# A change to a kernel

A Trainium2 kernel in raw Bass. Each change is traced through the code before it is run; then its result is given, and at the end why.

## The inputs

From the reference program:

~~~python
kernel_name = 'mk_gnn_ffn_d4_gnn_r8_af9ec4'
~~~

The reference program's inputs, by name, type and shape:

~~~text
x: float32 [384, 512]
src: int32 [6144]
dst: int32 [6144]
L0_gnn_Wv: float32 [512, 512]
L0_gnn_bv: float32 [512]
L0_gnn_Ww: float32 [1024, 1024]
L0_gnn_bw: float32 [1024]
L0_gnn_Wa: float32 [128, 1]
L0_gnn_ba: float32 [1]
L0_gnn_gamma: float32 [512]
L0_gnn_beta: float32 [512]
L1_gnn_W0: float32 [512, 512]
L1_gnn_b0: float32 [512]
L1_gnn_W1: float32 [512, 512]
L1_gnn_b1: float32 [512]
L1_gnn_W2: float32 [512, 512]
L1_gnn_b2: float32 [512]
L1_gnn_gn_weight: float32 [512]
L1_gnn_gn_bias: float32 [512]
L1_gnn_gn_mean_scale: float32 [512]
L1_ffn_w_up: float32 [256, 512]
L1_ffn_w_down: float32 [512, 256]
L2_gnn_W: float32 [512, 512]
L2_gnn_b: float32 [512]
L2_ffn_w_gating: float32 [512, 6]
L2_ffn_gamma: float32 [512]
L2_ffn_w1: float32 [6, 512, 256]
L2_ffn_w2: float32 [6, 256, 512]
L3_gnn_W_self: float32 [512, 512]
L3_gnn_W_neigh: float32 [512, 512]
L3_gnn_bias: float32 [512]
L3_gnn_gamma: float32 [512]
L3_gnn_beta: float32 [512]
L3_ffn_gate_w: float32 [64, 512]
L3_ffn_gate_b: float32 [64]
L3_ffn_w1: float32 [64, 512, 256]
L3_ffn_w3: float32 [64, 512, 256]
L3_ffn_w2: float32 [64, 256, 512]
~~~

## The kernel

This version passes the check below. Parts that the changes do not touch are left out, as marked.

~~~python
from contextlib import ExitStack
import concourse.bass as bass
from concourse import mybir
N = 384
D = 512
E = 6144
P = 128
NT = N // P
KD = D // P
ET = E // P
H = 8
HD = D // H
HW = 2 * HD
HV = HD + 1
F1 = 256
E2, F2 = 6, 256
E3, F3 = 64, 256
G3, TOPG, K3 = 8, 4, 8
ROUTED_SCALE = 2.5
LN_EPS = 1e-5
EPS = 1e-5
NEG = -3.0e38
NEG_FLOOR = -1.0e37
ROUND = 1.5 * 2.0 ** 23
SLOPE = 0.01
ROW = 2 * D + H
NGF = 15
# ... lines 28 to 35 stand in the diff
NWB, NWT = 11, 6
UPW, WROW = 2048, 3072
TOK = 512
CAP = 64
NOV = 8
OVER = 32
NTILE = E3 // 2 + NOV // 4
NOH = 4
NSM = 3
NXG = 4
f32 = mybir.dt.float32
bf16 = mybir.dt.bfloat16
f16 = mybir.dt.float16
f32r = mybir.dt.float32r
i32 = mybir.dt.int32
u32 = mybir.dt.uint32
SRC_PART = (slice(0, P * (NT - 1)), slice(P * (NT - 1), N))
NORMS = ("1", "3", "5", "6", "6b", "7", "8")
def nth(norm, tiles):
    return NT * NORMS.index(norm) + tiles
ALU = mybir.AluOpType
ACT = mybir.ActivationFunctionType
AX = mybir.AxisListType.X
def build(nc, a, out):
    ctx = ExitStack()
    with ctx:
        def sb(name, cols, dt=f32):
            return ctx.enter_context(nc.sbuf_tensor(name, [P, cols], dt))
        sems = {}
        def S(name):
            if name not in sems:
                sems[name] = ctx.enter_context(nc.semaphore(name))
            return sems[name]
        tab_src = nc.dram_tensor("tab_src", (N, ROW), f32, kind="Internal").ap()
        tab_dst = nc.dram_tensor("tab_dst", (N, ROW), f32, kind="Internal").ap()
        score = nc.dram_tensor("score", (N * N, H), f32, kind="Internal").ap()
        tok_tab = nc.dram_tensor("tok_tab", (TOK, D), f32, kind="Internal").ap()
        slot_tab = nc.dram_tensor("slot_tab", (N * E3, 4), i32, kind="Internal").ap()
        pick_out = nc.dram_tensor("pick_out", (N * K3, D), f32, kind="Internal").ap()
        with nc.sbuf_tensor("R1", [P, 18432], f32) as R1:
            pass
        sb("R1_before_spread", 17280)
        SPREAD = sb("R1_spread", NSM * N, f32r)
        with nc.sbuf_tensor("R2", [P, 18688], f32) as R2:
            pass
        sb("R2_before_results", 4608)
        RESULTS = sb("R2_results", 4 * D, f32r)
        sb("R2_after_results", 18688 - 4608 - 4 * D)
        WK = R1[:, 15360:18432]
        x_s = sb("x_s", NT * D)
        late = [sb(f"late{j}", n) for j, n in enumerate((3328, 3200, 3072))]
# ... lines 87 to 98 left out
        iota_h = sb("iota_h", N, f16)
        iota64 = sb("iota64", E3)
        fall48 = sb("fall48", 48)
        e_i = sb("e_i", 3 * ET, i32)
        e_f = sb("e_f", 4 * ET)
        e_h = sb("e_h", 2 * ET, f16)
        slot0 = sb("slot0", E3 * 4, i32)
        rest_rec = sb("rest_rec", 4, i32)
        most = sb("most", 1, i32)
        rec = sb("rec", NT * K3 * 4, i32)
        sm = sb("sm", 1536)
        smi = sb("smi", 32, u32)
        x3 = x_s[:, :].rearrange("p (t d) -> p t d", t=NT)
        xn3 = xn_s[:, :].rearrange("p (t d) -> p t d", t=NT)
        xT = xT_s[:, :].rearrange("p (k n) -> p k n", k=KD)
        cnt = cnt_s[:, :].rearrange("p (t n) -> p t n", t=NT)
        cntI = cntI_s[:, :].rearrange("p (t n) -> p t n", t=NT)
        src_i, dst_i, row_i = (e_i[:, j * ET:(j + 1) * ET] for j in range(3))
        src_f, dst_f, key_f, dup_f = (e_f[:, j * ET:(j + 1) * ET] for j in range(4))
        src_h, dst_h = e_h[:, 0:ET], e_h[:, ET:2 * ET]
        w_e3 = w_e[:, :].rearrange("p (t h) -> p t h", h=H)
        rec4 = rec[:, :].rearrange("p (t k c) -> p t k c", t=NT, k=K3)
        def r1(o, n, **kw):
            return R1[:, o:o + n]
        Ww = r1(0, 8192).rearrange("p (c n) -> p c n", c=8)
        Wv = r1(8192, 2048).rearrange("p (k n) -> p k n", k=KD)
        dup_s = R2[:, 1024:1536].bitcast(bf16)
        prod = [R2[:, 1536:2560], r1(ROW * NGD, 1024)]
        lsc = prod[0]
        ab = [R2[:, 2560 + ROW * j:2560 + ROW * j + ROW] for j in range(NT)] + [R2[:, 15384 + ROW * j:15384 + ROW * j + ROW] for j in range(NT)]
        oh_pe = R2[:, 5656:6040].bitcast(bf16).rearrange("p (s n) -> p s n", s=2)
        nodes_oh = r1(17464, 768).rearrange("p (s t e) -> p s t e", s=2, t=NT)
        ga = [r1(10240 + ROW * j, ROW) for j in range(7)] + [R2[:, 12288 + ROW * j:12288 + ROW * j + ROW] for j in range(3)]
        ga += [late[0][:, ROW * j:ROW * j + ROW] for j in range(3)] + [late[1][:, ROW * j:ROW * j + ROW] for j in range(2)]
        gd = [r1(ROW * j, ROW) for j in range(NGD)]
        mt = [r1(3072 * j, 3072).rearrange("p (n h) -> p n h", h=H) for j in range(NT)]
        mtf = [r1(3072 * j, 3072) for j in range(NT)]
        half_max = R2[:, 1024:2560]
        pT = [xT_s[:, 512 * j:512 * j + 512] for j in range(3)] + [r1(10240 + 512 * j, 512) for j in range(15)]
        wbuf = [r1(3072 * j, 3072) for j in range(5)] + [R2[:, 7680 + 3072 * j:10752 + 3072 * j] for j in range(3)] + [own[:, 0:3072] for own in late]
        w13 = [w[:, 0:2048].rearrange("p (k n) -> p k n", k=KD) for w in wbuf]
        w2e = [w[:, 2048:3072].rearrange("p (c n) -> p c n", c=2) for w in wbuf]
        L1W = R2[:, 0:6144].rearrange("p (l k n) -> p l k n", l=3, k=KD)
        F2W2 = R2[:, 0:6144].rearrange("p (e c n) -> p e c n", e=E2, c=2)
        F2W1 = R2[:, 6144:12288].rearrange("p (e k n) -> p e k n", e=E2, k=KD)
        L2W = R2[:, 12288:14336].rearrange("p (k n) -> p k n", k=KD)
        L3S = R2[:, 14336:16384].rearrange("p (k n) -> p k n", k=KD)
        L3N = R2[:, 16384:18432].rearrange("p (k n) -> p k n", k=KD)
        gateW = R2[:, 18432:18688].rearrange("p (k n) -> p k n", k=KD)
        B0 = 6144
        V = [R2[:, o:o + H * HV].rearrange("p (h c) -> p h c", c=HV) for o in (B0, B0 + H * HV, B0 + 5120)]
        wu = R2[:, B0 + 1536:B0 + 2560]
        wd = R2[:, B0 + 2560:B0 + 3584]
        bvr = R2[:, B0 + 3584:B0 + 4096]
        g0r = R2[:, B0 + 4096:B0 + 4608]
        b0r = R2[:, B0 + 4608:B0 + 5120]
# ... lines 155 to 160 stand in the diff
        ye = R2[:, 2560:4096].rearrange("p (t d) -> p t d", t=NT)
        yr = R2[:, 4096:5632].rearrange("p (t d) -> p t d", t=NT)
        xws = WK[:, 0:1536].rearrange("p (t d) -> p t d", t=NT)
        gT = WK[:, 1536:3072].rearrange("p (k n) -> p k n", k=KD)
        y6 = R2[:, 12288:13824].rearrange("p (t d) -> p t d", t=NT)
        ye7 = R2[:, 4096:5632].rearrange("p (t d) -> p t d", t=NT)
        hid = [WK[:, 768 * j:768 * j + 768].rearrange("p (c n) -> p c n", c=2) for j in range(2)]
        xg = [R2[:, D * j:D * j + D] for j in range(NXG)]
        xeT = [R2[:, 2048 + D * j:2048 + D * j + D].rearrange("p (k n) -> p k n", k=KD) for j in range(2)]
        act = [R2[:, 3072 + F3 * j:3072 + F3 * j + F3] for j in range(2)]
        hmid = [R2[:, 3584 + F3 * j:3584 + F3 * j + F3] for j in range(2)]
        hT = [R2[:, 4096 + F3 * j:4096 + F3 * j + F3].rearrange("p (c n) -> p c n", c=2) for j in range(2)]
        y_part = [[RESULTS[:, D * (2 * j + c):D * (2 * j + c) + D] for c in range(2)] for j in range(2)]
        spread = [SPREAD[:, N * j:N * j + N] for j in range(NSM)]
        rest_y, rest_oh = R2[:, 4608:5120], R2[:, 5120:5120 + N]
        slot_oh = [R2[:, 16896 + N // 2 * j:16896 + N // 2 * (j + 1)].bitcast(bf16).rearrange("p (t n) -> p t n", t=NT) for j in range(NOH)]
        first_oh = xg[0][:, 0:N].rearrange("p (t n) -> p t n", t=NT)
        b2r, b3r, g3r, be3r = (rows[:, D * j:D * j + D] for j in range(4))
        bcol = [cols[:, KD * j:KD * j + KD] for j in range(7)]
        xq = WK[:, 0:768].bitcast(bf16).rearrange("p (t d) -> p t d", t=NT)
        xqT = WK[:, 768:1536].bitcast(bf16).rearrange("p (k n) -> p k n", k=KD)
        hb = WK[:, 1536:2304].rearrange("p (t f) -> p t f", t=NT)
        hq = WK[:, 2304:2688].bitcast(bf16).rearrange("p (t f) -> p t f", t=NT)
        hqT = WK[:, 2688:3072].bitcast(bf16).rearrange("p (c n) -> p c n", c=2)
        hr, hd = (xT_s[:, 768 * j:768 * j + 768].rearrange("p (t f) -> p t f", t=NT) for j in range(2))
        wuq = wq[:, 0:1024].rearrange("p (k n) -> p k n", k=KD)
        wdq = wq[:, 1024:2048].rearrange("p (c n) -> p c n", c=2)
        wg_s = sb("wg_s", KD * E2)
        wg = wg_s[:, :].rearrange("p (k n) -> p k n", k=KD)
        iota_m = sb("iota_m", N, f16)
        tok_w = sb("tok_w", NT * E3 * 4, bf16)
        tok_w4 = tok_w[:, :].rearrange("p (t e c) -> p t e c", t=NT, e=E3)
        over_tw = sb("over_tw", NT * NOV * 4, bf16)
        over_tw4 = over_tw[:, :].rearrange("p (t e c) -> p t e c", t=NT, e=NOV)
        slot_tok = sb("slot_tok", NTILE, i32)
        slot_f = sb("slot_f", 2 * NTILE)
        place1_s = sb("place1", NT * E3)
        place1 = place1_s[:, :].rearrange("p (t e) -> p t e", t=NT)
        over_place = sb("over_place", NT * NOV)
        over_place3 = over_place[:, :].rearrange("p (t e) -> p t e", t=NT)
        over_id = sb("over_id", NOV, i32)
        load_s = sb("load_s", E3)
        tri8 = sb("tri8", G3 * G3)
        te = "p (t e) -> p t e"
        scores8, biased, masked, replaced, selw, place = (
            WK[:, o:o + NT * E3].rearrange(te, t=NT) for o in (0, 192, 704, 896, 1088, 1280))
        top_in_group = WK[:, 384:576].rearrange("p (g m) -> p g m", m=8)
        beats, ties = WK[:, 1952:2144], WK[:, 2144:2336]
# ... lines 209 to 216 left out
            return e // 2 if e < E3 else E3 // 2 + (e - E3) // 4
        def parts(i):
            if i < E3 // 2:
                return [(2 * i + h, slice(CAP * h, CAP * h + CAP)) for h in range(2)]
            return [(E3 + 4 * (i - E3 // 2) + q, slice(OVER * q, OVER * q + OVER)) for q in range(4)]
        def taken_over(i):
            return [e for e in range(NWB, E3 + NOV) if tile_of(e - NWB) == i]
        def loaded(i):
            return 16 * sum(len(parts(j)) for j in range(i % NWT, i + 1, NWT))
        small = {}
        used = [0]
        def V_(name, n):
            if name not in small:
                small[name] = sm[:, used[0]:used[0] + n]
                used[0] += n
                assert used[0] <= 1536
            return small[name]
        xin, srcd, dstd = a["x"], a["src"], a["dst"]
        tiles = "(t p) d -> p t d"
        chunks = "(k p) n -> p k n"
        def rest(eng, one_expert, before=None, after=None):
            eng.wait_ge(S("over_ready"), 2)
            fullest = eng.value_load(most[0:1, 0:1], min_val=0, max_val=N)
            with eng.If(fullest > CAP):
                if before is not None:
                    before()
                for s in range(NT):
                    with eng.Fori(0, E3) as e:
                        one_expert(eng, s, e, e + (E3 * s + 1))
                if after is not None:
                    after()
        block = ctx.enter_context(nc.Block())
        @block.sync
        def _(sp):
            ww = a["L0_Ww"].rearrange("(c p) n -> p c n", p=P)
            sp.dma_start(x3[:, 0], xin[0:P, :]).then_inc(S("x_loaded0"), 16)
            sp.dma_start(Ww[:, 0:4, 0:D], ww[:, 0:4, 0:D]).then_inc(S("Ww_loaded_src0"), 16)
            sp.dma_start(x3[:, 1:NT], xin[P:N, :].rearrange(tiles, p=P)).then_inc(S("x_loaded1"), 16)
            sp.dma_start(Ww[:, 0:4, D:2 * D], ww[:, 0:4, D:2 * D]).then_inc(S("Ww_loaded_src1"), 16)
            sp.dma_start(src_i, srcd.rearrange("(p t) -> p t", p=P)).then_inc(S("edges_loaded"), 16)
            sp.dma_start(dst_i, dstd.rearrange("(p t) -> p t", p=P)).then_inc(S("edges_loaded"), 16)
            for row, name in ((war, "L0_Wa"), (bar, "L0_ba")):
                sp.dma_start(row, a[name].partition_broadcast(P)).then_inc(S("rows0_loaded"), 16)
            sp.dma_start(Ww[:, 4:8, :], ww[:, 4:8, :]).then_inc(S("Ww_loaded_dst"), 16)
            sp.dma_start(bwr, a["L0_bw"].partition_broadcast(P)).then_inc(S("Ww_loaded_dst"), 16)
            for t in range(NT):
                sp.wait_ge(S("src_rows_ready"), 2 * t + 2)
                sp.dma_start(tab_src[P * t:P * t + P, :], ab[t]).then_inc(S("src_rows_stored"), 16)
            for t in range(NT):
# ... lines 266 to 271 stand in the diff
            sp.dma_start(wu.rearrange("p (k n) -> p k n", k=KD), a["L1_wu"].rearrange(chunks, p=P)).then_inc(S("value_bit_loaded"), 16)
            sp.dma_start(wd.rearrange("p (k n) -> p k n", k=2), a["L1_wd"].rearrange(chunks, p=P)).then_inc(S("value_bit_loaded"), 16)
            sp.wait_ge(S("consts_ready"), 1)
            spare = tok_tab[0:2 * P, :].rearrange("(p c) (j d) -> p c j d", c=2, d=P)[:, 1]
            sp.dma_start(spare, ident[:, None, :].to_broadcast([P, D // P, P])).then_inc(S("tokens_stored"), 16)
            sp.wait_ge(S("no_token_ready"), 5)
            slots = slot_tab.rearrange("(s p e) c -> s p (e c)", s=NT, p=P)
            for q in range(NT):
                sp.dma_start(slots[q], slot0[:, :]).then_inc(S("slots_filled"), 16)
            sp.wait_ge(S("V_ready"), NT)
            for j in range(2):
                sp.wait_ge(S(f"scores_stored{j}"), 8 * ET)
            own = score[0:N * P, :].rearrange("(p n) h -> p n h", p=P)
            sp.dma_start(mt[0][:, 0:N // 2], own[:, 0:N // 2]).then_inc(S("half_back"), 16)
            sp.dma_start(mt[0][:, N // 2:N], own[:, N // 2:N]).then_inc(S("read_back0"), 16)
            for i in range(1, NT):
                sp.dma_start(mt[i], score[N * P * i:N * P * (i + 1), :].rearrange("(p n) h -> p n h", p=P)).then_inc(S(f"read_back{i}"), 16)
            for j, name in enumerate(("L2_b", "L3_bias", "L3_gamma", "L3_beta")):
                sp.dma_start(rows[:, D * j:D * j + D], a[name].partition_broadcast(P)).then_inc(S("rows_loaded"), 16)
            sp.dma_start(gateb[:, :], a["L3_gate_b"].partition_broadcast(P)).then_inc(S("rows_loaded"), 16)
            sp.dma_start(wg, a["L2_w_gating"].rearrange(chunks, p=P)).then_inc(S("weights_loaded"), 16)
            sp.dma_start(cols[:, :], a["fcols"]).then_inc(S("rows_loaded"), 16)
            sp.dma_start(L2W, a["L2_W"].rearrange(chunks, p=P)).then_inc(S("weights_loaded"), 16)
            sp.dma_start(L3S, a["L3_self"].rearrange(chunks, p=P)).then_inc(S("weights_loaded"), 16)
            sp.dma_start(L3N, a["L3_neigh"].rearrange(chunks, p=P)).then_inc(S("weights_loaded"), 16)
            sp.dma_start(gateW, a["L3_gate_w"].rearrange(chunks, p=P)).then_inc(S("weights_loaded"), 16)
            sp.wait_ge(S("x_ready"), NT * 0 + NT)
            for l in range(3):
                sp.dma_start(L1W[:, l], a[f"L1_W{l}"].rearrange(chunks, p=P)).then_inc(S(f"L1W{l}_loaded"), 16)
            def load_up(e, rows_):
                sp.dma_start(wbuf[e % NWB][:, 0:UPW], rows_[:, 0:UPW]).then_inc(S(f"up_w{tile_of(e) % NWT}"), 16)
            def load_down(e, rows_):
                sp.dma_start(wbuf[e % NWB][:, UPW:WROW], rows_[:, UPW:WROW]).then_inc(S(f"down_w{tile_of(e) % NWT}"), 16)
            def load_expert(e):
                load_up(e, a["L3_w"][e])
                load_down(e, a["L3_w"][e])
            for e in range(5):
                load_expert(e)
            sp.wait_ge(S("wq_ready"), 2)
            sp.dma_start(F2W1, a["L2_w1"].rearrange("e (k p) n -> p e k n", p=P)).then_inc(S("F2W_loaded"), 16)
            sp.wait_ge(S("h_out_psum"), NT)
            sp.dma_start(F2W2, a["L2_w2"].rearrange("e (c p) n -> p e c n", p=P)).then_inc(S("F2W_loaded"), 16)
            sp.wait_ge(S("neighT_ready"), KD)
            load_expert(8)
            for t in range(NT):
                sp.wait_ge(S("xn_ready"), nth("8", t + 1))
                own = tok_tab[0:2 * P, :].rearrange("(p c) d -> p c d", c=2)[:, 0, :] if t == 0 else tok_tab[P + P * t:2 * P + P * t, :]
                sp.dma_start(own, xn3[:, t]).then_inc(S("tokens_stored"), 16)
            sp.wait_ge(S("x_ready"), NT * 7)
# ... lines 321 to 349 left out
        def _(pool):
# ... lines 351 to 366 left out
            step(pool.iota(iota_h[:, :], pattern=[[1, N]], base=0, channel_multiplier=0, **imprecise))
# ... lines 368 to 374 left out
            for c, value in enumerate((TOK, N * K3, 0, 0)):
# ... lines 376 to 395 left out
            def gather_src(u):
                j, t = u % NGF, BY_DMA[u]
                if u == NGF - 1:
                    pool.wait_ge(S("score_filled"), 16 * 9)
                if u >= NGF:
                    pool.wait_ge(S("rows_added"), BY_DMA[u - NGD] + 1)
                pool.indirect_dma_start(out=ga[j], out_offset=None, in_=tab_src[:, :],
                                        in_offset=bass.IndirectOffsetOnAxis(ap=src_i[:, t:t + 1], axis=0)).then_inc(S("first_src_rows") if u < NEARLY else S("next_src_rows") if u < NGF else S(f"edge_rows{u % NGD}"), 16)
            def gather_dst(u):
                j, t = u % NGD, BY_DMA[u]
                if u >= NGD:
                    pool.wait_ge(S("rows_added"), BY_DMA[u - NGD] + 1)
# ... lines 408 to 424 left out
            for u in range(NDMA):
                if scattered <= BY_DMA[u] - 4:
# ... lines 427 to 432 left out
                while scattered <= BY_DMA[u] - 3:
                    scatter_score(scattered)
                    scattered += 1
            while scattered < ET:
# ... lines 437 to 479 left out
        def _(pe):
# ... lines 481 to 505 left out
            for t in range(NT):
                pe.wait_ge(S("xT_ready"), nth("1", t + 1))
                for half in range(2):
                    if t:
                        pe.wait_ge(S("src_half_ready"), 2 * (t - 1) + half + 1)
                    else:
                        pe.wait_ge(S(f"Ww_loaded_src{half}"), 16)
                    project(t, 3 + half, xT, Ww[:, 0:4, D * half:D * half + D]).then_inc(S("src_rows_psum"), 1)
                    if t == 0:
                        transposes("1", half + 1).then_inc(S("xT_psum"), 1)
                    if t == 1:
                        if half == 0:
                            pe.wait_ge(S("edge_idx_ready"), 1)
                        keys(half)
            pe.wait_ge(S("Ww_loaded_dst"), 32)
            for t in range(NT):
                for half in range(2):
                    if t:
                        pe.wait_ge(S("dst_half_ready"), 2 * (t - 1) + half + 1)
                    project(t, (5, 0)[half], xT, Ww[:, 4:8, D * half:D * half + D]).then_inc(S("dst_rows_psum"), 1)
            for g in range(DUP_TABLE, DUP_EARLY):
                keys(g)
            pe.wait_ge(S("src_rows_ready"), 2 * NT)
            pe.wait_ge(S("dst_rows_ready"), 2 * NT)
            def turn_onehots(t):
                i = BY_PE.index(t)
                pe.wait_ge(S("pe_onehot_ready"), i + 1)
                if i:
                    pe.wait_ge(S("w_ready"), BY_PE[i - 1] + 1)
                for b in range(2):
                    for s in range(NT):
                        last = pe.transpose(pbh[5][:, P * (NT * b + s):P * (NT * b + s) + P], oh_pe[:, b, P * s:P * s + P], identb[:, :])
                last.then_inc(S("pe_onehot_turned"), 1)
            def take_rows(t, share):
                i = BY_PE.index(t)
                if share == 0:
                    pe.wait_ge(S("nodes_onehot"), i + 1)
                    if i:
                        pe.wait_ge(S("prod_ready"), BY_PE[i - 1] + 1)
                    if 1 <= i <= NT:
                        pe.wait_ge(S("V_ready"), i)
                b, s = share // NT, share % NT
                own = nodes_oh[:, b, s, :]
                for half in range(2):
                    last = pe.matmul(pb[3 + half][:, :], own, ab[share][:, D * half:D * half + D], start=(share == 0), stop=(share == 2 * NT - 1))
                last = pe.matmul(pb[5][:, 400:400 + H], own, ab[share][:, 2 * D:ROW], start=(share == 0), stop=(share == 2 * NT - 1), skip_group_check=True)
                if share == 2 * NT - 1:
                    last.then_inc(S("edge_rows_psum"), 1)
            def project_v(v):
                pe.wait_ge(S("value_bit_loaded"), 96)
                pe.wait_ge(S("prod_ready"), BY_PE[v] + 1)
# ... lines 557 to 570 stand in the diff
                if ahead:
                    if ahead[0] - e == LEAD:
                        turn_onehots(ahead[0])
                    for share in SHARES.get(ahead[0] - e, ()):
                        take_rows(ahead[0], share)
                elif e // 8 in range(1, 1 + NT):
                    project_v(e // 8 - 1)
            pe.wait_ge(S("cnt_ready"), NT)
            pe.wait_ge(S("dup_used"), 2 * (ET // 4) - 1)
            for t in range(NT):
                for s in range(NT):
                    pe.matmul(pb[6][:, t:t + 1], cnt[:, s, P * t:P * t + P], ones[:, 0:1], start=(s == 0), stop=(s == NT - 1))
            for s in range(NT):
                pe.matmul(pb[7][:, 0:N], ones[:, :], cnt[:, s, :], start=(s == 0), stop=(s == NT - 1))
            pe.wait_ge(S("cnt_ready"), 2 * NT + 2)
            pe.matmul(pb[6][:, 8:10], ones[:, :], V_("wabs", 2), start=True, stop=True).then_inc(S("deg_neigh_psum"), 1)
            keep_busy(5, 18)
            pe.wait_ge(S("V_ready"), NT)
            def transpose_scores(i, c):
                pe.wait_ge(S("shifted_ready"), NT * i + c + 1)
                for half in range(2):
                    u = 2 * (NT * i + c) + half
                    if u >= 2:
                        pe.wait_ge(S("probs_ready"), u - 1)
                    for j in range(4):
                        last = pe.transpose(pb[u % 2][:, P * j:P * j + P], mt[i][:, P * c:P * c + P, 4 * half + j], ident[:, :])
                    last.then_inc(S("scoresT_psum"), 1)
            def attend(i, c):
                pe.wait_ge(S("probs_ready"), 2 * (NT * i + c) + 2)
                if i == NT - 1 and c == 0:
                    pe.wait_ge(S("half_sc_ready"), 1)
                for h in range(H):
                    last = pe.matmul(pb[2 + 2 * i + h // 4][:, HV * (h % 4):HV * (h % 4) + HV], pT[2 * (NT * i + c) + h // 4][:, P * (h % 4):P * (h % 4) + P],
                                     V[c][:, h, :], start=(c == 0 and h % 4 == 0), stop=(c == NT - 1), skip_group_check=True)
                if c == NT - 1:
                    last.then_inc(S("attended_psum"), 1)
            for u in range(NT * NT):
                transpose_scores(u // NT, u % NT)
                if u:
                    attend((u - 1) // NT, (u - 1) % NT)
            attend(NT - 1, NT - 1)
            pe.wait_ge(S("shifter_added"), NT)
            keep_busy(7, 14)
            for t in range(NT):
                transposes("3", t).then_inc(S("xT_psum"), 1)
            for l in range(3):
                pe.wait_ge(S(f"L1W{l}_loaded"), 16)
                if l == 0:
# ... lines 619 to 635 left out
            for t in range(NT):
                for k in range(KD):
                    pe.matmul(pb[3 + t][:, P * k:P * k + P], ident[:, :], x3[:, t, P * k:P * k + P], start=(k == 0), stop=False, skip_group_check=True)
            for k in range(KD):
                pe.wait_ge(S("hT_ready"), 2 * KD + k + 1)
                for t in range(NT):
                    last = pe.matmul(pb[3 + t][:, P * k:P * k + P], xT[:, k, P * t:P * t + P], ident[:, :], start=False, stop=True, skip_group_check=True)
# ... lines 643 to 771 left out
            def find_slots(i):
# ... lines 773 to 778 left out
                for e, part in parts(i):
                    for t in range(NT):
                        own = tok_w4[:, t, e, :] if e < E3 else over_tw4[:, t, e - E3, :]
                        last = pe.matmul(pb[6][part, o:o + 4], slot_oh[i % NOH][:, t, part], own, start=(t == 0), stop=(t == NT - 1), tile_position=(0, part.start))
# ... lines 783 to 829 left out
            def combine_last():
                i = NTILE - 1
                pe.wait_ge(S("spread_ready"), NTILE)
                for c, part in enumerate(("y_high_ready", "y_low_ready")):
                    pe.wait_ge(S(part), NTILE)
                    for t in range(NT):
                        last = pe.matmul(pb[t][:, :], spread[i % NSM][:, P * t:P * t + P], y_part[i % 2][c], start=False, stop=(c == 1), skip_group_check=True)
                        if c == 1:
                            last.then_inc(S("combined"), 1)
            def combine(i):
                pe.wait_ge(S("spread_ready"), i + 1)
                pe.wait_ge(S("y_low_ready"), i + 1)
                for t in range(NT):
                    for c in range(2):
                        last = pe.matmul(pb[t][:, :], spread[i % NSM][:, P * t:P * t + P], y_part[i % 2][c], start=(i == 0 and c == 0), stop=False, skip_group_check=True)
# ... lines 845 to 877 left out
            def multiply_rest(pe, s, e, nth_):
# ... lines 879 to 895 left out
                for t in range(NT):
                    last = pe.matmul(pb[t][:, :], rest_oh[:, P * t:P * t + P], rest_y, start=False, stop=True, skip_group_check=True)
# ... lines 898 to 900 left out
        def _(act_):
# ... lines 902 to 905 left out
            def roots(*values):
                rooted[0] += 1
                act_.wait_ge(S("root_asked"), rooted[0])
                for n_, (o, v, plus) in enumerate(values):
# ... lines 910 to 924 left out
            for t in range(NT):
                for half in range(2):
                    act_.wait_ge(S("src_rows_psum"), 2 * t + half + 1)
                    act_.activation(ab[t][:, D * half:D * half + D], pb[3 + half][:, :], ACT.Copy).then_inc(S("src_half_ready"), 1)
                    if t == 0:
                        copy_T("1", half + 1)
# ... lines 931 to 933 left out
            for t in range(ET - 1):
                if t + LEAD in BY_PE:
                    turn_back(BY_PE.index(t + LEAD))
                act_.wait_ge(S("prod_ready"), t + 1)
                for h in range(H):
                    own = prod[t % 2][:, P * h:P * h + P]
                    act_.activation(own, own, ACT.Copy, accum_out=w_e3[:, t, h:h + 1]).then_inc(S("heads_summed"), 1)
            act_.wait_ge(S("onehot_used"), ET)
            act_.wait_ge(S("w_ready"), ET)
# ... lines 943 to 947 left out
            for j, w in enumerate((wu, wd)):
# ... lines 949 to 1085 left out
        def _(dve):
            issued = [0]
            def go(ins):
                issued[0] += 1
                return ins.then_inc(S("dve_step"), 1)
# ... lines 1091 to 1139 left out
                        if norm is None:
                            go(ins)
                        else:
                            ins.then_inc(S("xn_ready"), 1)
                if norm is None:
                    settle()
                else:
                    dve.wait_ge(S("xn_ready"), nth(norm, NT))
            def tile_root(y, t):
                one(dve.bn_stats(st[:, t, :], y))
                aggregate(t)
                dve.wait_ge(S("root_asked"), asked[0])
            def tile_norm(dst, src, t):
                dve.wait_ge(S("root_ready"), asked[0])
                one(dve.reciprocal(rstd[:, t:t + 1], rstd[:, t:t + 1]))
                ts(dst[:, t, :], src[:, t, :], mv[:, t, 0:1], rstd[:, t:t + 1], ALU.subtract, ALU.mult).then_inc(S("xn_ready"), 1)
            for t in range(NT):
                dve.wait_ge(S(f"x_loaded{min(t, 1)}"), 16)
                tile_root(x3[:, t, :], t)
                tile_norm(xn3, x3, t)
            dve.wait_ge(S("xn_ready"), nth("1", NT))
            dve.wait_ge(S("edges_loaded"), 32)
            go(dve.tensor_copy(src_f, src_i))
            go(dve.tensor_copy(dst_f, dst_i))
            go(dve.tensor_copy(src_h, src_i))
            go(dve.tensor_copy(dst_h, dst_i))
            settle()
            one(stt(key_f, src_f, float(N), dst_f, ALU.mult, ALU.add))
            dve.wait_ge(S("consts_ready"), 1)
            go(ts(ident16[:, 0:P], ident[:, :], float(N), None, ALU.mult))
            dve.tensor_copy(ident16[:, P:2 * P], ident[:, :]).then_inc(S("dve_step"), 1)
            issued[0] += 1
            settle()
            dve.engine_nop().then_inc(S("edge_idx_ready"), 1)
            dve.wait_ge(S("rows0_loaded"), 32)
            waL, waR = V_("waL", P), V_("waR", P)
            go(ts(waL, war, SLOPE, None, ALU.mult))
            go(ts(waR, war, 1.0 - SLOPE, None, ALU.mult))
            settle()
            heads = "p (h c) -> p h c"
            waL3 = bc(waL[:, None, :], [P, H // 2, P])
            def linear_part(row, half, ready, bias=None):
                own, o = lsc[:, D * half:D * half + D].rearrange(heads, h=H // 2), 2 * D + H // 2 * half
                share = row[:, o:o + H // 2]
                one(tt(own, row[:, D * half:D * half + D].rearrange(heads, h=H // 2), waL3, ALU.mult))
                if bias is None:
                    ins = dve.tensor_reduce(share, own, AX, ALU.add)
                else:
# ... lines 1188 to 1193 stand in the diff
                dve.wait_ge(S("key_psum"), g + 1)
                keys = pb[6 + g % 2]
                if g:
                    stt(dup_scr[:, P:2 * P], pb[7 - g % 2][:, 3 * P:4 * P], key_f[:, t:t + 1], ones,
                        ALU.is_equal, ALU.mult, accum_out=dup0_f[:, g:g + 1]).then_inc(S("dup_used"), 1)
                for j in range(4):
                    e = t + j
                    lo = P * (j - 1) if j else 0
                    go(stt(dup_scr[:, 256 * j:256 * j + P * (j + 1) - lo], keys[:, lo:P * (j + 1)], key_f[:, e:e + 1],
                           before_s[:, 0:2 * P] if j else tri, ALU.is_equal, ALU.mult, accum_out=dup_f[:, e:e + 1]))
                if g:
                    dve.wait_ge(S("dup_used"), 2 * g)
                    settle()
                    go(tt(dup_f[:, t:t + 1], dup_f[:, t:t + 1], dup0_f[:, g:g + 1], ALU.add))
                settle()
                stt(row_i[:, t:t + 4], dup_f[:, t:t + 4], 262144.0, key_f[:, t:t + 4], ALU.mult, ALU.add).then_inc(S("dup_used"), 1)
                dve.wait_ge(S("dup_used"), 2 * g + 1)
            for t in range(NT):
# ... lines 1212 to 1217 stand in the diff
                dve.wait_ge(S("Ww_loaded_dst"), 32)
                for half in range(2):
                    dve.wait_ge(S("dst_rows_psum"), 2 * t + half + 1)
# ... lines 1221 to 1226 stand in the diff
                dve.wait_ge(S("rows_added"), t + 1)
                dve.wait_ge(S("prod_ready"), t + 1)
                one(dve.tensor_reduce(w_e3[:, t, :], prod[t % 2].rearrange(heads, h=H), AX, ALU.add))
            def add_linear(t):
# ... lines 1231 to 1250 stand in the diff
                    seek_duplicates(t // 4)
                if t % 8 == 1 and 1 <= t // 8 < 1 + NT:
                    v = t // 8 - 1
                    dve.wait_ge(S("value_bit_loaded"), 96)
                    dve.wait_ge(S("V_psum"), v + 1)
                    go(dve.tensor_copy(V[v][:, :, HD], ones[:, 0:H]))
                    tt(V[v][:, :, 0:HD], pb[4][:, :].rearrange(heads, h=H), bvr.rearrange(heads, h=H), ALU.add).then_inc(S("V_ready"), 1)
                if t >= 2:
                    dve.wait_ge(S("heads_summed"), H * (t - 1))
                waR3 = bc(waR[:, None, :], [P, H, P])
                if t >= 2:
                    add_linear(t - 2)
                if t in BY_PE:
                    dve.wait_ge(S("edge_rows_psum"), BY_PE.index(t) + 1)
                    for half, ready in enumerate(("rows_added", "prod_ready")):
                        stt(prod[t % 2][:, D * half:D * half + D].rearrange(heads, h=H // 2), pb[3 + half][:, :].rearrange(heads, h=H // 2), 0.0,
                            waR3[:, 0:H // 2], ALU.max, ALU.mult).then_inc(S(ready), 1)
                else:
                    u = BY_DMA.index(t)
                    j = u % NGF
                    if u == 0:
                        dve.wait_ge(S("first_src_rows"), 16 * NEARLY)
                    if u == NEARLY:
                        dve.wait_ge(S("next_src_rows"), 16 * (NGF - NEARLY))
                    dve.wait_ge(S(f"edge_rows{u % NGD}"), 16 * sum(1 if e < NGF else 2 for e in range(u % NGD, u + 1, NGD)))
                    tt(ga[j], ga[j], gd[u % NGD], ALU.add).then_inc(S("rows_added"), 1)
                    dve.wait_ge(S("rows_added"), t + 1)
                    stt(prod[t % 2].rearrange(heads, h=H), ga[j][:, 0:2 * D].rearrange(heads, h=H), 0.0, waR3,
                        ALU.max, ALU.mult).then_inc(S("prod_ready"), 1)
            sum_heads(ET - 1)
            add_linear(ET - 2)
            add_linear(ET - 1)
            outdeg = V_("outdeg", 3)
            dve.wait_ge(S("value_bit_loaded"), 96)
            for t in range(NT):
                go(tt(x3[:, t, :], x3[:, t, :], b0r, ALU.add))
            dve.wait_ge(S("cnt_ready"), 2 * NT)
            for s in range(NT):
                go(tt(cntI[:, s, P * s:P * s + P], cntI[:, s, P * s:P * s + P], ident[:, :], ALU.add))
            nmax = V_("nmax", 24)
            dis, dinv, wsc, half_sc = V_("dis", 3), V_("dinv", 3), V_("wsc", 2), V_("half_sc", 4)
            def row_max(i):
                m = nmax[:, H * i:H * i + H]
                if i == 0:
                    dve.wait_ge(S("half_back"), 16)
                    one(tt(half_max[:, 0:768], mtf[i][:, 0:768], mtf[i][:, 768:1536], ALU.max))
                    one(tt(half_max[:, 0:384], half_max[:, 0:384], half_max[:, 384:768], ALU.max))
                    dve.wait_ge(S("read_back0"), 16)
# ... lines 1299 to 1327 left out
            def take_attended(t):
                dve.wait_ge(S("attended_psum"), t + 1)
                own = [pb[2 + 2 * t + j][:, 0:4 * HV].rearrange("p (h c) -> p h c", c=HV) for j in range(2)]
                for j in range(2):
                    go(ts(rs[:, H * t + 4 * j:H * t + 4 * j + 4], own[j][:, :, HD], 1e-30, None, ALU.max))
                settle()
                one(dve.reciprocal(rs[:, H * t:H * t + H], rs[:, H * t:H * t + H]))
                for j in range(2):
                    go(tt(y0[:, t, 256 * j:256 * j + 256].rearrange("p (h c) -> p h c", c=HD), own[j][:, :, 0:HD],
# ... lines 1337 to 1359 left out
            first = V_("first", 144).rearrange("p (t c) -> p t c", t=NT)
# ... lines 1361 to 1363 left out
            go(stt(first, xn3[:, :, 64:112], 0.5, bc(fall48[:, None, :], [P, NT, 48]), ALU.is_gt, ALU.mult))
# ... lines 1365 to 1369 left out
            go(dve.tensor_reduce(far, V_("first", 144).rearrange("p (c i) -> p c i", i=16), AX, ALU.max))
# ... lines 1371 to 1409 left out
            ones2 = first[:, :, 0:32].rearrange("p t (c i) -> p t c i", i=16)
            one(tt(ones2, bc(iota64[:, None, None, 0:16], [P, NT, 2, 16]), bc(nibs[:, :, :, None], [P, NT, 2, 16]), ALU.is_equal))
            go(tt(first[:, :, 0:32], first[:, :, 0:32], bc(amp[:, :, None], [P, NT, 32]), ALU.mult))
            settle()
            dve.wait_ge(S("shifter_added"), NT)
            tt(x3[:, :, 128:160], x3[:, :, 128:160], first[:, :, 0:32], ALU.add).then_inc(S("x_ready"), NT)
# ... lines 1416 to 1530 left out
            for t in range(NT):
# ... lines 1532 to 1541 left out
                one(ts(gm6[:, 8 * t:8 * t + 8], iota64[:, 0:8], idx[:, t:t + 1], den6[:, t:t + 1], ALU.is_equal, ALU.mult))
# ... lines 1543 to 1586 left out
            other, own = bc(g3[:, :, None, :], [P, NT, G3, G3]), bc(g3[:, :, :, None], [P, NT, G3, G3])
            be, ti = (v.rearrange("p (t g m) -> p t g m", t=NT, g=G3) for v in (beats, ties))
            go(tt(be, other, own, ALU.is_gt))
            one(tt(ti, other, own, ALU.is_equal))
# ... lines 1591 to 1610 left out
            def onehots(i):
                if i >= NOH:
                    dve.wait_ge(S("slots_psum"), i - NOH + 1)
                for e, part in parts(i):
                    for t in range(NT):
                        if e < E3:
                            ts(slot_oh[i % NOH][:, t, part], iota_h[:, 1:CAP + 1], place1[:, t, e:e + 1], None, ALU.is_equal).then_inc(S("slot_onehot"), 1)
                        else:
                            ts(slot_oh[i % NOH][:, t, part], iota_h[:, CAP + 1:CAP + OVER + 1], over_place3[:, t, e - E3:e - E3 + 1], None, ALU.is_equal).then_inc(S("slot_onehot"), 1)
# ... lines 1620 to 1635 left out
            def spread_slots(i):
# ... lines 1637 to 1639 left out
                ts(spread[i % NSM], iota_m[:, :], slot_f[:, 2 * i:2 * i + 1], None, ALU.is_equal).then_inc(S("spread_ready"), 1)
# ... lines 1641 to 1644 left out
            scr8 = R2[:, 17664:17664 + NOV * E3].rearrange("p (j e) -> p j e", j=NOV)
            mine = R2[:, 17664 + NOV * E3:17664 + 2 * NOV * E3].rearrange("p (j e) -> p j e", j=NOV)
# ... lines 1647 to 1656 left out
            def choose_overfull():
                one(tt(mine, bc(rank_b[:, None, :], [P, NOV, E3]), bc(iota64[:, 0:NOV, None], [P, NOV, E3]), ALU.is_equal))
# ... lines 1659 to 1684 left out
            for e, part in parts(0):
                for t in range(NT):
                    ts(first_oh[:, t, part], iota_h[:, 1:CAP + 1], place1[:, t, e:e + 1], None, ALU.is_equal).then_inc(S("first_onehot"), 1)
# ... lines 1688 to 1736 left out
            def find_picks():
# ... lines 1738 to 1749 left out
                for t in range(NT):
                    for k in range(K3):
                        c = K3 * t + k
                        go(stt(scr8[:, k, :], iota64[:, :], idx8f[:, c:c + 1], place[:, t, :], ALU.is_equal, ALU.mult, accum_out=pick_row_f[:, c:c + 1]))
                        go(stt(mine[:, k, :], iota64[:, :], idx8f[:, c:c + 1], selw[:, t, :], ALU.is_equal, ALU.mult, accum_out=recf[:, t, k, 2:3]))
# ... lines 1755 to 1757 left out
            def gate_rest(dve, s, e, nth_):
# ... lines 1759 to 1763 left out
                ts(rest_oh, iota_m[:, :], rest_code, rest_rec[:, 2:3].bitcast(f32), ALU.is_equal, ALU.mult).then_inc(S("rest_spread"), 1)
# ... lines 1765 to 1802 left out
~~~

## The check

Each version is built for the chip and then run in the instruction-level simulator with its race detector on. The run must end, and the outputs must be finite and agree with the reference within bounds. A version can fail by a data race, a semaphore race, a deadlock, NaN or inf, wrong values, a read of memory that it has not written, or a refusal by the build. The simulator fills memory that was never written with NaN and refuses most reads of bytes that still belong to an earlier tile.

## Change 1, to the kernel above

~~~diff
--- before.py
+++ after.py
@@ -28,8 +28,11 @@
 NEARLY = 13
 BY_PE = tuple(range(7, ET, 8))
 BY_DMA = tuple(t for t in range(ET) if t not in BY_PE)
+COUNTED_EARLY = BY_DMA[:12]
 NDMA = len(BY_DMA)
 LEAD = 6
+def counted(e):
+    return len(COUNTED_EARLY) + sum(t not in COUNTED_EARLY for t in range(e + 1))
 SHARES = {5: (0,), 4: (1, 2), 3: (3,), 2: (4, 5)}
 DUP_TABLE, DUP_EARLY = 2, 7
 NGD = 6
@@ -155,6 +158,7 @@
         bwr = R2[:, B0 + 5120:B0 + 6144]
         oh = R2[:, 0:768].bitcast(bf16).rearrange("p (b s n) -> p b s n", b=2, s=2)
         abs_scr = [R2[:, 2560 + 512 * j:3072 + 512 * j].bitcast(bf16) for j in range(2)]
+        early_oh = [R2[:, 6144 + 384 * k:6528 + 384 * k].bitcast(bf16).rearrange("p (s n) -> p s n", s=2) for k in range(len(COUNTED_EARLY))]
         war = R2[:, 768:896]
         bar = R2[:, 896:897]
         y0 = R2[:, 1024:2560].rearrange("p (t d) -> p t d", t=NT)
@@ -266,6 +270,7 @@
                 sp.wait_ge(S("dst_rows_ready"), 2 * t + 2)
                 sp.dma_start(tab_dst[P * t:P * t + P, :], ab[NT + t]).then_inc(S("dst_rows_stored"), 16)
             sp.wait_ge(S("rows_added"), 3)
+            sp.wait_ge(S("onehot_used"), len(COUNTED_EARLY))
             sp.dma_start(Wv, a["L0_Wv"].rearrange(chunks, p=P)).then_inc(S("value_bit_loaded"), 16)
             for row, name in ((bvr, "L0_bv"), (g0r, "L0_gamma"), (b0r, "L0_beta")):
                 sp.dma_start(row, a[name].partition_broadcast(P)).then_inc(S("value_bit_loaded"), 16)
@@ -557,14 +562,19 @@
                 project(v, 4, xT, Wv).then_inc(S("V_psum"), 1)
             pe.wait_ge(S("src_half_ready"), 2 * NT)
             pe.wait_ge(S("dst_half_ready"), 2 * NT)
-            for e in range(ET):
-                own = oh_pe if e in BY_PE else oh[:, e % 2]
-                if e not in BY_PE:
-                    pe.wait_ge(S("onehot_ready"), e + 1)
+            def count_edges(own, first, last_one):
                 for s in range(NT):
                     last = pe.matmul(pb[s][:, 0:N], own[:, 0, P * s:P * s + P], own[:, 1, :],
-                                     start=(e == 0), stop=(e == ET - 1), skip_group_check=True)
+                                     start=first, stop=last_one, skip_group_check=True)
                 last.then_inc(S("onehot_used"), 1)
+            for k, own in enumerate(early_oh):
+                pe.wait_ge(S("onehot_ready"), k + 1)
+                count_edges(own, k == 0, False)
+            for e in range(ET):
+                if e not in COUNTED_EARLY:
+                    if e not in BY_PE:
+                        pe.wait_ge(S("onehot_ready"), counted(e))
+                    count_edges(oh_pe if e in BY_PE else oh[:, e % 2], False, e == ET - 1)
                 if e % 4 == 3 and DUP_EARLY <= (e + 1) // 4 < ET // 4:
                     keys((e + 1) // 4)
                 ahead = [t for t in BY_PE if 0 <= t - e <= LEAD]
@@ -1188,6 +1198,11 @@
                     one(dve.tensor_reduce(share, own, AX, ALU.add))
                     ins = ts(share, share, bias, None, ALU.add)
                 ins.then_inc(ready, 1)
+            def onehots_for(o, t, ready):
+                go(ts(o[:, 0, :], iota_h[:, :], src_f[:, t:t + 1], None, ALU.is_equal))
+                ts(o[:, 1, :], iota_h[:, :], dst_f[:, t:t + 1], None, ALU.is_equal).then_inc(ready, 1)
+            def early_onehots(k):
+                onehots_for(early_oh[k], COUNTED_EARLY[k], S("onehot_ready"))
             dup_scr, dup0_f = dup_s, V_("dup0_f", ET // 4)
             def seek_duplicates(g):
                 t = 4 * g
@@ -1212,6 +1227,7 @@
                 for half in range(2):
                     dve.wait_ge(S("src_half_ready"), 2 * t + half + 1)
                     linear_part(ab[t], half, S("src_rows_ready"))
+                    early_onehots(2 * t + half)
                     if t == 1:
                         seek_duplicates(half)
             for t in range(NT):
@@ -1221,6 +1237,7 @@
                     tt(ab[NT + t][:, D * half:D * half + D], pb[(5, 0)[half]][:, :], bwr[:, D * half:D * half + D], ALU.add).then_inc(S("dst_half_ready"), 1)
                     dve.wait_ge(S("dst_half_ready"), 2 * t + half + 1)
                     linear_part(ab[NT + t], half, S("dst_rows_ready"), bar)
+                    early_onehots(2 * (NT + t) + half)
             for g in range(DUP_TABLE, DUP_EARLY):
                 seek_duplicates(g)
             def sum_heads(t):
@@ -1231,20 +1248,16 @@
                 dve.wait_ge(S("heads_summed"), H * min(t + 1, ET - 1))
                 share = pb[5][:, 400:400 + H] if t in BY_PE else ga[BY_DMA.index(t) % NGF][:, 2 * D:ROW]
                 tt(w_e3[:, t, :], w_e3[:, t, :], share, ALU.add).then_inc(S("w_ready"), 1)
-            def onehots_for(o, t, ready):
-                go(ts(o[:, 0, :], iota_h[:, :], src_f[:, t:t + 1], None, ALU.is_equal))
-                ts(o[:, 1, :], iota_h[:, :], dst_f[:, t:t + 1], None, ALU.is_equal).then_inc(ready, 1)
             for t in range(ET):
-                if t >= 2:
-                    dve.wait_ge(S("onehot_used"), t - 1)
                 if t in BY_PE:
                     dve.engine_nop().then_inc(S("onehot_ready"), 1)
-                else:
+                elif t not in COUNTED_EARLY:
+                    dve.wait_ge(S("onehot_used"), counted(t - 2))
                     onehots_for(oh[:, t % 2], t, S("onehot_ready"))
                 if t + LEAD in BY_PE:
                     i = BY_PE.index(t + LEAD)
                     if i:
-                        dve.wait_ge(S("onehot_used"), BY_PE[i - 1] + 1)
+                        dve.wait_ge(S("onehot_used"), counted(BY_PE[i - 1]))
                     onehots_for(oh_pe, t + LEAD, S("pe_onehot_ready"))
                 settle()
                 if t % 4 == 0 and t // 4 >= DUP_EARLY:
~~~

### Trace

1. The diff in order.
 - Constants: `COUNTED_EARLY = BY_DMA[:12]` and `counted(e)`.
 - Views: `early_oh[k]` at R2 6144+384k.
 - SP: a wait on `onehot_used` >= 12 before the `value_bit_loaded` loads.
 - PE: counting split into an early loop and a main loop, into pb[0..2].
 - DVE: `onehots_for` moved up; `early_onehots` called in the src and dst row loops.
 - DVE main loop: one-hots only for late tiles, with waits through `counted`.

2. Numbers. BY_PE is 7,15,23,31,39,47. BY_DMA[:12] is 0..6 and 8..12. `counted(7)`=13, `counted(12)`=13, `counted(13)`=14, `counted(14)`=15, `counted(15)`=16, `counted(47)`=12+36=48. The calls use k=2t+half (0..5) and 2(3+t)+half (6..11), so all twelve slots are written once and in order. The functions and views are defined before use.

3. Does `early_oh` fit and hit nothing live? Each slot is 384 fp32 columns, or 768 bf16, which is (s=2, n=384). The span is R2 6144..10752. Neighbours: ab[0..2] at 2560..5656, oh_pe 5656..6040, b0r 10752..11264, bwr 11264..12288, ga[7..9] from 12288, ab[3..5] 15384..18480. None overlaps. The span does cover V[0] 6144..6664, V[1] 6664..7184, wu 7680..8704, wd 8704..9728, bvr to 10240 and g0r to 10752. No allocation grows.

4. Can a load of wu, wd, bvr or g0r land on a slot still read? SP now waits `onehot_used` >= 12. The increment sits on the last matmul of each `count_edges`, and the first twelve are exactly the slots k=0..11. The Trainium skill's TensorE page states that matmuls complete in program order, so 12 means all slots have been read. b0r is outside the span. This closes.

5. Can DVE's V writes hit a slot? V[0] is written at t=9 after `V_psum` >= 1. That comes from `project_v(0)` at PE e=8, after the early loop on PE and after `value_bit_loaded` 96. V[1] comes at t=17, later still. Both are closed by `V_psum`.

6. Is anything else using 6144..10752 while DVE fills it early? Printed users wbuf[5..7], RESULTS, L1W and the like are later layers. The score filler's source is not printed, but `gather_src` waits `score_filled` before u=14, whose ga[14] is in late[1], which points away from R2. Other uses in left-out lines cannot be tested.

7. Inputs of the early one-hots. src_f and dst_f are written with `go` and settled before. iota_h is written by Pool; DVE waits `consts_ready` >= 1 before the row loops. Whether that increment follows the iota is in left-out lines. The old first use at t=0 likewise came before `first_src_rows` was awaited, with no direct Pool wait printed other than `consts_ready`. This stays a small open point. Operands are DVE, SBUF, f16 in and bf16 out, as the main loop used.

8. Does `onehot_ready` count right? Early writes give 1..12. Main loop: t=0..6 add nothing; t=7's nop gives 13; t=8..12 nothing; t=13 gives 14; t=14 gives 15; t=15's nop 16; t=47's nop 48. PE waits k+1 for the early slots, 14 for e=13, 15 for e=14, 17 for e=16. These match. Only DVE increments it, and `dve_step` is counted by `go`, so the extra steps fall into the next settle consistently.

9. `oh` reuse. t=13 waits 13 and is the first writer of oh[:,1]; t=14 is the first of oh[:,0]. t=16 waits `counted(14)`=15, and e=14 was the last reader of oh[:,0]. t=17 waits 16, and e=13 was the last reader of oh[:,1]. t=21 waits `counted(19)`, whose reader is e=19. t=46 waits `counted(44)`=45, the reader e=44. All are freed first.

10. oh_pe. It is written at t=1 for edge tile 7; PE at e=1 waits `pe_onehot_ready` 1 and reads it again at e=7, the thirteenth count. The rewrite at t=9 waits `counted(7)`=13. At t=17 it waits `counted(15)`=16. Both readers are done.

11. PE is no longer paced by `onehot_ready` for e<13. Can it overrun a bank? `take_rows(7)` at e=2..5 writes pb[3], pb[4] and pb[5], whose earlier readers are covered by `src_half_ready` 6 and `dst_half_ready` 6 and, for ACT's read of the turned one-hots in pb[5], by `nodes_onehot` 1. `project_v(0)` on pb[4] waits `prod_ready` 8. `turn_onehots(15)` at e=9 waits `w_ready` 8, covering pb[5]. `take_rows(15)` waits `prod_ready` 8 and `V_ready` 1. Every bank has its own wait.

12. DVE lost the `onehot_used` wait for small t and for BY_PE tiles. What else did it guard? prod reuse has `heads_summed`; PSUM rows have `edge_rows_psum`; V has `V_psum`. prod[1] at R1 6192 lies in Ww, and DVE has waited on all six `dst_rows_psum` before the main loop. Nothing visible depended on the dropped waits.

13. Accumulation. Early counting starts after `dst_half_ready` 6, so pb[0]'s row reader has finished. `first` is true at k=0 for each of pb[0], pb[1] and pb[2]; all later counts have start false, and stop falls at e=47. Between them, keys use pb[6] and pb[7], take_rows 3..5 and project_v 4, so no start clears bits in 0..2. The sum is order independent, and all 48 tiles are counted once.

14. Cycles? The early loop needs DVE's row loops and, through the keys ahead of it, DVE's duplicate searches, which need earlier PE projections and keys. SP's wait on 12 needs no value weights. PE e=8 then waits for the weights and DVE t=7; DVE t=7 needs `take_rows(7)` at e=5, which waits for `nodes_onehot` from ACT; ACT's printed `turn_back` call comes at its t=1, after `prod_ready` 1. DVE t=9 needs 13, met at e=7, then `V_psum`. The final ACT wait on 48 equals 12+36. No cycle appears.

15. Weighing. The riskiest new access is the one-hots sharing bytes with wu, wd, bvr, g0r and V, closed by the `onehot_used` wait of 12 and by `V_psum`. The remaining doubt is the unseen iota and R2 uses. The forecast is that the version passes.

Verdict before the run: it passes the check (chance of passing: 89 in 100).

### Result

The version passed the check.

## Why change 1 passed

A near version failed with a data race:

~~~text
RaceCondition: Single-core race (core 0)
WRITE(R2) without proper synchronization with prior op READ(R2) which is PE instruction #153, but this WRITE is only synchronized with PE instructions through #123. The current op is SDMA packets on HWDGE queue of SP (qSPDynamicHW) engines 0,1,2,3,4,5,6,7,8,9,10,11,12,13,14,15 (#17 on engine 0).
Prior Instruction I-1687 :  PE Matmult out=[dt.float32@bank2_set:[[512, 128], [1, 384]]] in=[dt.bfloat16@R2_set+19584:[[37376, 128], [1, 384]], dt.bfloat16@R2_set+19456:[[37376, 128], [1, 128]]] start_tensor_calc=False stop_tensor_calc=False tile_size=(128, 128) tile_position=(0, 0)  update:S[onehot_used]++1
[cut]
~~~

From that version to this one:

~~~diff
--- before.py
+++ after.py
@@ -271,4 +271,5 @@
                 sp.dma_start(tab_dst[P * t:P * t + P, :], ab[NT + t]).then_inc(S("dst_rows_stored"), 16)
             sp.wait_ge(S("rows_added"), 3)
+            sp.wait_ge(S("onehot_used"), len(COUNTED_EARLY))
             sp.dma_start(Wv, a["L0_Wv"].rearrange(chunks, p=P)).then_inc(S("value_bit_loaded"), 16)
             for row, name in ((bvr, "L0_bv"), (g0r, "L0_gamma"), (b0r, "L0_beta")):
~~~

The easiest place to break is R2 6144..10752. The twelve `early_oh` slots lie there, and the SP queue later loads `bvr`, `g0r`, `wu` and `wd` into the same columns.

The old guard, `sp.wait_ge(S("rows_added"), 3)`, tells of DVE progress and of the PE work that DVE had waited for, not of PE's early counts. DVE can reach it without PE having counted the early tiles. The added `sp.wait_ge(S("onehot_used"), len(COUNTED_EARLY))` waits for 12. `count_edges` increments once per tile, on its third matmul, and the first twelve increments belong to slots 0..11. The TensorE page says matmuls complete in program order, so 12 means every slot has been read.

The near version lacks only that line. Its message names a Matmult that updates `onehot_used` and reads R2 at +19456 and +19584, in rows of 37376 elements. In bf16 elements that is a slot base of 19200, fp32 column 9600, so k=9 (6144+384·9), and bank 2 is s=2. The slot spans 9600..9984 and meets `wd` (to 9728) and `bvr` (from 9728). The racing SP DMA is likely `bvr`: it is index 17 if the printed SP DMAs are counted from 0. The wait covered PE only through #123, not #153. The rule comes from the message and the code.

On a chip. No chip run of this version is shown, and a pass in the simulator leaves that open.

The trace in hindsight. The forecast was right, and step 4 decided it with the line that the near version lacks.

Step 6 is partly false: "Printed users wbuf[5..7], RESULTS, L1W" of 6144..10752. `L1W` is 0..6144, `wbuf[6]` starts at 10752 and `wbuf[7]` at 13824, all outside; `wbuf[5]`, part of `F2W1` and part of `RESULTS` are inside.

Step 14 is false in "take_rows(7) at e=5, which waits for `nodes_onehot`": that wait is at share 0, e=2; e=5 issues shares 4 and 5. No cycle follows either way.

Steps 6 and 7 left doubts over unprinted R2 users and the iota order. The pass settles both for the simulator only.

To carry over. When early-filled buffers are laid over bytes that a later DMA loads, check that the DMA's queue has a wait from which the last read's completion follows, for example on the last reader's semaphore at the count that covers that read, or on an engine that has itself waited for those reads, since a wait on another engine's progress alone does not show that the reads have finished.
